# A change to a kernel

A Trainium2 kernel in raw Bass. Each change is traced through the code before it is run; then its result is given, and at the end why.

## The inputs

From the reference program:

~~~python
kernel_name = 'mk_adaln_attn_ffn_d1_seqx_r4_7b1700'
~~~

The reference program's inputs, by name, type and shape:

~~~text
x: float32 [64, 64, 256]
itok_B_0_2: int32 [64]
L0_cond_Wi0: float32 [5, 256, 1024]
L0_cond_Wi1: float32 [5, 256, 1024]
L0_cond_Wo: float32 [5, 1024, 256]
L0_cond_sWi0: float32 [256, 1024]
L0_cond_sWi1: float32 [256, 1024]
L0_cond_sWo: float32 [1024, 256]
L0_cond_g0: float32 [512, 256]
L0_cond_g1: float32 [256, 2]
L0_attn_Wq: float32 [256, 256]
L0_attn_bq: float32 [256]
L0_attn_Wk: float32 [256, 256]
L0_attn_bk: float32 [256]
L0_attn_Wv: float32 [256, 256]
L0_attn_bv: float32 [256]
L0_attn_Wo: float32 [256, 256]
L0_attn_bo: float32 [256]
L0_cond2_expert_wi: float32 [4, 256, 1024]
L0_cond2_expert_wo: float32 [4, 1024, 256]
L0_cond2_share_wi: float32 [3, 256, 1024]
L0_cond2_share_wo: float32 [3, 1024, 256]
L0_cond2_gate_vecs: float32 [3, 4]
L0_cond2_gate_w1: float32 [1024, 256]
L0_cond2_gate_w2: float32 [256, 4]
L0_ffn_rW1: float32 [256, 1024]
L0_ffn_rb1: float32 [1024]
L0_ffn_rW2: float32 [1024, 1024]
L0_ffn_rb2: float32 [1024]
L0_ffn_rW3: float32 [1024, 8]
L0_ffn_rb3: float32 [8]
L0_ffn_eW1: float32 [8, 256, 1024]
L0_ffn_eb1: float32 [8, 1024]
L0_ffn_eW2: float32 [8, 1024, 256]
L0_ffn_eb2: float32 [8, 256]
~~~

## The kernel

This version passes the check below. Parts that the changes do not touch are left out, as marked.

~~~python
import numpy as np
import concourse.bass as bass
from concourse import mybir
from contextlib import ExitStack
F32, F16, BF16, I32, U32 = (mybir.dt.float32, mybir.dt.float16, mybir.dt.bfloat16,
                            mybir.dt.int32, mybir.dt.uint32)
ALU = mybir.AluOpType
ACT = mybir.ActivationFunctionType
AX = mybir.AxisListType
ds = bass.ds
B, S, D, F = 64, 64, 256, 1024
NT = B * S
KC, FC = D // 128, F // 128
H, HD = 16, 16
TYPES, E2 = 3, 4
NE, CAP = 8, int(S / 8 * 1.25)
GB = 4
CH = GB * S
NCH = (B + TYPES * (GB - 1)) // GB
NTP = NT + CH
# ... lines 21 to 24 left out
NA = B // GB
# ... lines 26 to 28 left out
SX, SW = 4.0, 64.0
SH = SX * SW
SO = SH * SW
SY, SA = 16.0, 16.0
SQ = SY * SA
# ... lines 34 to 38 left out
C_EXP = 3
E_SHARE = ((12, 13), (1, 2), (11, 14))
# ... lines 41 to 48 left out
def build(nc, a):
    ctx = ExitStack()
    with ctx:
        def sb(name, shape, dt):
            return ctx.enter_context(nc.sbuf_tensor(name, shape, dt))
# ... lines 54 to 58 left out
        xh = sb("xh", [128, 2, KC, NTP], F16)
# ... lines 60 to 62 left out
        pidx = sb("pidx", [128, 1], F32)
        ident = sb("ident", [128, 128], F32)
        ident16 = sb("ident16", [128, 128], F16)
        identb = sb("identb", [128, 128], BF16)
        upper = sb("upper", [128, 128], F32)
        upperb = sb("upperb", [128, 128], BF16)
        causal = sb("causal", [128, 8, S], BF16)
        head_mask = sb("head_mask", [128, 8], F32)
        half_mask = sb("half_mask", [128, 2], F32)
        tbl = sb("tbl", [128, 148], I32)
        wab = sb("wab", [128, 2, 20], F32)
        small = sb("small", [128, 232], F32)
        gate_in = sb("gate_in", [128, 4, KC, B + GB], F32)
        gates = sb("gates", [128, B, 4], F32)
        bias = sb("bias", [128, 8 + 16 + 64], F32)
# ... lines 78 to 81 left out
        ps = ctx.enter_context(nc.psum_tensor("ps", [128, 8, 512], F32))
        def region(slot, nbytes, dt, at=0):
# ... lines 84 to 88 left out
        def attn_buf(nbytes, dt):
            v = region(ATTN_WORK, nbytes, dt, at[0])
            at[0] += nbytes
            assert at[0] <= 8 * SLOT * 2
            return v
        ex = attn_buf(2048, F32).rearrange("p (k n) -> p k n", k=KC)
        sh = attn_buf(2048, F32).rearrange("p (k n) -> p k n", k=KC)
        xin = attn_buf(2048, F32).rearrange("p (k n) -> p k n", k=KC)
        x1 = attn_buf(2048, F32).rearrange("p (k n) -> p k n", k=KC)
# ... lines 98 to 104 stand in the diff
        oh_ = attn_buf(2048, F16).rearrange("p (h k n) -> p h k n", h=2, k=KC)
        def vp(r, j):
# ... lines 107 to 110 left out
        mx = small[:, 0:32].rearrange("p (r n) -> p r n", r=2)
        sm = small[:, 32:64].rearrange("p (r n) -> p r n", r=2)
        rs = small[:, 64:96].rearrange("p (r n) -> p r n", r=2)
        h1 = region(H1_SLOT, 16384, F16).rearrange("p (f h n) -> p f h n", f=FC, h=2)
        h2 = region(H2_SLOT, 16384, F16).rearrange("p (f h n) -> p f h n", f=FC, h=2)
        zsrc = region(ZSRC_SLOT, 8192, F32).rearrange("p (j k n) -> p j k n", j=4, k=KC)
# ... lines 117 to 140 left out
        yo = misc[:, 3072:3584].rearrange("p (u b k n) -> p u b k n", u=2, b=2, k=KC)
        ab = bias[:, 0:8].rearrange("p (w k) -> p w k", w=4)
# ... lines 143 to 148 stand in the diff
        starts, nchunks = small[:, 216:219], small[:, 220:223]
        gsum, tmp3 = small[:, 224:227], small[:, 228:231]
        scr = misc[:, 256:512]
# ... lines 152 to 159 left out
        T_START, T_OFFC, T_OFFE, T_POS, T_PERM = 0, 20, 40, 64, 84
        cshare_d = scratch("cshare_d", [128, KC, NTP], F32)
        cexp_d = scratch("cexp_d", [128, KC, NTP], F32)
        x1_d = scratch("x1_d", [128, KC, NT], F32)
        src_d = [scratch(f"src{j}_d", [128, KC, NTP], F32) for j in range(4)]
        eout_d = scratch("eout_d", [NE * PER_E, 2 * D], F16)
        s = {n: sem(n) for n in (
            "iotas", "dve", "small_in", "bias_in", "type_oh", "order_mm", "batch_oh", "perm_mm", "pexp",
# ... lines 168 to 174 stand in the diff
            "w3_in", "w3",
            "oh", "pos_mm", "ssub", "sexp", "slot_oh", "zt_mm", "zt", "dp_mm", "xe_hi", "xe_lo", "ct_mm", "ct",
            "eb1", "eb2_in", "eb2", "m_mm", "m_t", "m_hi", "m_lo", "m_out", "ev", "eo_hi", "eo_lo", "eo_st0", "eo_st1", "eo_st2", "eo_st3",
            "fin_in0", "fin_in1", "fin_mm", "fin", "fin_st0", "fin_st1")}
        class FfnPass:
            def __init__(self, name, iters, n, gated, dynamic, two_experts, slots, need_w, out_d, feat):
# ... lines 181 to 184 left out
                self.l1, self.hi, self.h, self.l2, self.ev, self.feat_done, self.st = (
                    sem(f"{name}_{x}") for x in ("l1", "hi", "hidden", "l2", "evac", "feat", "store"))
# ... lines 187 to 201 left out
        ce = FfnPass("ce", NCH // 2, CH, True, True, False, C_EXP, 12, cexp_d, 0)
        es = [FfnPass(f"s{j}", B // 16, 512, False, False, False, E_SHARE[j], 14 + (0, 3, 5)[j], src_d[1 + j], 1 + j)
# ... lines 204 to 206 left out
        def before(p):
            return {"ce": cs, "s1": es[0], "s2": es[1], "ee": es[2]}.get(p.name)
        def w16(slot, part, col, width=128):
# ... lines 210 to 215 stand in the diff
            nc.gpsimd.iota(row[:, :], [[1, 128]], base=0, channel_multiplier=0,
                           allow_small_or_imprecise_dtypes=True).then_inc(s["iotas"], 1)
            nc.gpsimd.iota(pidx[:, :], [[1, 1]], base=0, channel_multiplier=1,
                           allow_small_or_imprecise_dtypes=True).then_inc(s["iotas"], 1)
            loads = [(a["c_swi0"], 0, SW, None), (a["c_swi1"], 1, SW, None), (a["c_swo"], 2, SW, None)]
# ... lines 221 to 232 left out
            loads += [(a["m_w1"][0], MOE_W[0][0], SW, (es[2].l2, 2 * es[2].iters)), (a["m_w2"][0], MOE_W[0][1], SW, None)]
            for e in range(1, NE):
                wait = (s["slot_oh"], 1) if e == 1 else (s["m_out"], 2 * (e - 1))
# ... lines 236 to 243 stand in the diff
                        pool.wait_ge(s["w_ready"], i)
                    fetch(i + 1)
                if wait is not None:
                    pool.wait_ge(*wait)
                st = wstage[:, i % 2, :]
                hi, lo = (arena[:, slot * SLOT + h * MAT:slot * SLOT + (h + 1) * MAT] for h in (0, 1))
                nc.gpsimd.tensor_scalar(st, st, scale, None, ALU.mult).then_inc(s["wchain"], 1)
                pool.wait_ge(s["wchain"], 2 * i + 1)
# ... lines 252 to 257 stand in the diff
            sp.dma_start(gate_vec, a["gv"].partition_broadcast(128)).then_inc(s["small_in"], 16)
            sp.dma_start(bias[:, :], a["bias"]).then_inc(s["bias_in"], 16)
# ... lines 260 to 264 left out
            def x_group(g, u, fresh=False):
# ... lines 266 to 268 left out
                for j in range(8):
                    load_x(xf[:, u, :, j * S:(j + 1) * S], g * 16 + (8 * u + j)).then_inc(s[f"x_in{u}"], 16)
# ... lines 271 to 306 left out
            def exsh(c):
                sp.dma_start(ex, cexp_d[:, :, ds(c * CH, CH)]).then_inc(s["exsh_in"], 16)
                sp.dma_start(sh, cshare_d[:, :, ds(c * CH, CH)]).then_inc(s["exsh_in"], 16)
# ... lines 310 to 325 stand in the diff
            sp.dma_start(misc[:, 4608:6656], a["e_g1"]).then_inc(s["gw_in"], 16)
            sp.dma_start(misc[:, 1024:1032], a["e_g2"]).then_inc(s["gw_in"], 16)
            sp.dma_start(misc[:, 2560:2624], a["r_w3"]).then_inc(s["w3_in"], 16)
            def z_load(k):
                for j in range(4):
                    sp.dma_start(zsrc[:, j, :, :], src_d[j][:, :, ds(k * CH, CH)]).then_inc(s["z_in"], 16)
# ... lines 332 to 344 left out
            with sp.Fori(0, NP // 2) as half_t:
                t = half_t * 2
                for u in range(2):
                    sp.wait_ge(s["fin"], t + (u + 1))
                    sp.wait_ge(s["tables"], 1)
                    for b2 in range(2):
                        b = sp.value_load(tbl[0:1, ds(t * 2 + (2 * u + b2 + T_PERM), 1)], min_val=0, max_val=B - 1)
                        sp.dma_start(a["out"][ds(b, 1)].rearrange("b p (k n) -> p (b k) n", k=KC),
                                     yo[:, u, b2, :, :]).then_inc(s[f"fin_st{u}"], 16)
# ... lines 354 to 356 left out
        def _(pe):
            mm = nc.tensor.matmul
            pe.wait_ge(s["type_oh"], 1)
            mm(ps[:, 0, 0:TYPES], ones[0:B, :], type_oh, start=True, stop=True)
            mm(ps[0:B, 1, 0:TYPES], upper[0:B, 0:B], type_oh, start=True, stop=True).then_inc(s["order_mm"], 1)
            pe.wait_ge(s["batch_oh"], 1)
            mm(ps[0:1, 2, 0:B], pidx[0:B, 0:1], batch_oh, start=True, stop=True).then_inc(s["perm_mm"], 1)
            def ffn(p):
                pe.wait_ge(s["w_ready"], p.need_w)
                if p is cs:
                    pe.wait_ge(s["tables"], 1)
# ... lines 368 to 374 stand in the diff
                def at_chunk(i, half):
                    if not p.dynamic:
                        return 0, (i * 2 + half) * 512
# ... lines 378 to 382 left out
                def weight(off, half, matrix, part, col):
# ... lines 384 to 386 left out
                    return arena[:, ds(off + base, 128)]
                def first(i, st, place):
                    half, f = divmod(st, FC)
# ... lines 390 to 395 stand in the diff
                            for n, (wp, xp) in enumerate(SPLIT):
                                last = mm(ps[:, bank, col:col + p.n], weight(off, half, g, wp, k * F + f * 128),
                                          xh[:, xp, k, ds(start, p.n)],
                                          start=(k == 0 and n == 0), stop=(k == KC - 1 and n == 2))
                    last.then_inc(p.l1, 1)
                def second(i, st, place):
# ... lines 402 to 407 stand in the diff
                            last = mm(ps[:, 4 + 2 * half + m, 0:p.n],
                                      weight(place[0], half, 2 if p.gated else 1, wp, f * D + m * 128),
                                      hid[:, st % 4, hp, 0:p.n], start=(f == 0 and n == 0),
                                      stop=(f == FC - 1 and n == 2))
                    if f == FC - 1:
                        last.then_inc(p.l2, 1)
# ... lines 414 to 450 left out
            def wide_products(dst, w, m, data):
                for k in range(KC):
                    for j, (wp, xp) in enumerate(SPLIT):
                        last = mm(dst, w16(ATTN_W, wp, (w * KC + k) * D + m * 128), data(xp, k),
                                  start=(k == 0 and j == 0), stop=(k == KC - 1 and j == 2))
# ... lines 456 to 494 stand in the diff
                                last = mm(ps[:, 6 + b // 2, (b % 2) * D:(b % 2 + 1) * D],
                                          yd[:, yp, k, b, :, :].rearrange("p r n -> p (r n)"),
                                          w16(ATTN_W, wp, (2 * KC + k) * D, D),
# ... lines 498 to 521 stand in the diff
            with pe.Fori(2, NA) as c:
                attn(c, True, True)
# ... lines 524 to 608 left out
            def expert_in(e, par, st):
                half, f = divmod(st, FC)
# ... lines 611 to 619 left out
            def expert_out(e, par, st):
                half, f = divmod(st, FC)
# ... lines 622 to 668 left out
        def _(act):
            fn = nc.scalar.activation
# ... lines 671 to 678 left out
            def ffn(p):
                def hidden(i, st):
                    act.wait_ge(p.l1, i * 16 + (st + 1))
                    bank, col = p.bank(st, 0)
# ... lines 683 to 688 left out
                def evacuate(i, half):
# ... lines 690 to 692 left out
                    if p.two_experts:
                        if half == 0:
# ... lines 695 to 697 left out
                            fn(outb[:, :, 0:p.n], ps[:, 4:6, 0:p.n], ACT.Copy,
                               scale=wab[:, 0, ds(i, 1)]).then_inc(p.ev, 1)
# ... lines 700 to 702 left out
                    fn(outb[:, :, 0:p.n], ps[:, 4 + 2 * half:6 + 2 * half, 0:p.n], ACT.Copy,
                       scale=1 / SO).then_inc(p.ev, 1)
# ... lines 705 to 718 left out
            def gate(turn):
                act.wait_ge(s["gsub"], turn)
                fn(gates[:, :, 0:2 * turn], gates[:, :, 0:2 * turn], ACT.Exp).then_inc(s["gexp"], 1)
            ffn(cs)
            ffn(ce)
            gate(1)
            def y_parts(c):
# ... lines 726 to 754 stand in the diff
                    last.then_inc(s["o_hi"], 1)
                if new:
                    act.wait_ge(s["v_mm"], c + 1)
                    for r in range(2):
                        for j in range(2):
# ... lines 760 to 777 stand in the diff
            gate(2)
            def z_parts(k):
                act.wait_ge(s["z_sum"], k + 1)
                act.wait_ge(ee.l2, 2 * ee.iters)
                fn(xh[:, 0, :, ds(k * CH, CH)], zsrc[:, 0, :, :], ACT.Copy, scale=SZ).then_inc(s["z_hi"], 1)
            def rhidden(c, st, fresh):
                act.wait_ge(s["r_mm"], c * 16 + (st + 1))
                if st < FC:
                    src, dst, b_, scale = ps[:, st % 4, :], h1[:, st, 0, :], rb1[:, st:st + 1], 1.0
                else:
                    fo = st - FC
                    src, dst, b_, scale = ps[:, 4 + fo % 2, :], h2[:, fo, 0, :], rb2[:, fo:fo + 1], 1 / SW
# ... lines 790 to 792 left out
                fn(dst, src, ACT.Relu, bias=b_, scale=scale).then_inc(s["r_hi"], 1)
# ... lines 794 to 819 left out
            def ehidden(e, st):
                half, f = divmod(st, FC)
# ... lines 822 to 867 left out
        def _(dve):
            v = nc.vector
            links = [0]
            def link(ins):
                ins.then_inc(s["dve"], 1)
                links[0] += 1
                dve.wait_ge(s["dve"], links[0])
# ... lines 875 to 898 left out
            p0, p1, start, typ, t_ = (scr[:, 96 + 20 * j:116 + 20 * j] for j in range(5))
# ... lines 900 to 917 left out
            def x_group(g, u):
                dve.wait_ge(s["x_hi"], g + 1)
                v.scalar_tensor_tensor(xh[:, 1, :, ds(g * 512, 512)], xf[:, u, :, :], SX, xh[:, 0, :, ds(g * 512, 512)],
                                       ALU.mult, ALU.subtract).then_inc(s["x_lo"], 1)
# ... lines 922 to 939 left out
            v.memset(upperb[0:64, 64:128], 0.0)
            link(v.tensor_scalar(half_mask[:, 1:2], pidx[:, 0:1], 64.0, None, ALU.is_ge))
            v.tensor_scalar(half_mask[:, 0:1], half_mask[:, 1:2], -1.0, 1.0, ALU.mult, ALU.add)
            link(v.scalar_tensor_tensor(gsum[:, 0:1], half_mask[:, 1:2], -64.0, pidx[:, 0:1], ALU.mult, ALU.add))
            link(v.tensor_scalar(scr[:, 0:64], row[:, 0:64], gsum[:, 0:1], MASKED, ALU.is_gt, ALU.mult))
            v.tensor_copy(causal[:, :, :], scr[:, 0:64].unsqueeze(1).to_broadcast([128, 8, S]))
# ... lines 946 to 952 stand in the diff
            def ffn(p):
                def hidden(i, st):
                    bank, col = p.bank(st, 1 if p.gated else 0)
                    src, n = ps[:, bank, col:col + p.n], i * 16 + (st + 1)
                    if p.gated:
# ... lines 958 to 960 left out
                        v.tensor_tensor(hid[:, st % 4, 1, 0:p.n], p.fbuf(st), hid[:, st % 4, 0, 0:p.n],
                                        ALU.subtract).then_inc(p.h, 1)
                    else:
                        dve.wait_ge(p.hi, n)
                        v.scalar_tensor_tensor(hid[:, st % 4, 1, 0:p.n], src, 0.0, hid[:, st % 4, 0, 0:p.n],
                                               ALU.max, ALU.subtract).then_inc(p.h, 1)
                def evacuate(i, half):
                    if p.two_experts:
                        if half == 0:
                            return
                        dve.wait_ge(p.l2, i * 2 + 2)
# ... lines 972 to 977 left out
                    nb = p.n // S
                    if p.dynamic:
                        c = i if p.two_experts else i * 2 + half
                        b0 = dve.value_load(tbl[0:1, ds(c + T_POS, 1)], min_val=0, max_val=B)
                    else:
                        b0 = (i * 2 + half) * nb
# ... lines 984 to 998 left out
            def gate(n_out, turn):
# ... lines 1000 to 1011 left out
                v.tensor_tensor(g, logits, over_j, ALU.subtract).then_inc(s["gsub"], 1)
# ... lines 1013 to 1016 left out
                dve.sem_inc(s["gates"], 1)
# ... lines 1018 to 1087 stand in the diff
                        last = v.scalar_tensor_tensor(oh_[:, 1, m, :], ps[:, 4, m * CH:(m + 1) * CH], ab[:, 2, m:m + 1],
                                                      oh_[:, 0, m, :], ALU.add, ALU.subtract)
                    last.then_inc(s["o_lo"], 1)
                if new:
                    dve.wait_ge(s["v_hi"], c + 1)
                    for r in range(2):
                        for j in range(2):
# ... lines 1095 to 1120 stand in the diff
            gate(4, 2)
            dve.wait_ge(s["w3_in"], 16)
            raw = misc[:, 2560:2624].rearrange("p (f e) -> p f e", f=FC)
            link(v.tensor_scalar(w3[:, 0, :, :], raw, SW, None, ALU.mult))
            v.scalar_tensor_tensor(w3[:, 1, :, :], raw, SW, w3[:, 0, :, :], ALU.mult, ALU.subtract).then_inc(s["w3"], 1)
# ... lines 1126 to 1132 stand in the diff
                                zsrc[:, 0:2, :, :].rearrange("p j k n -> p j (k n)"),
                                zsrc[:, 2:4, :, :].rearrange("p j k n -> p j (k n)"), ALU.add).then_inc(s["zchain"], 1)
                dve.wait_ge(s["zchain"], k * 2 + 2)
                v.tensor_tensor(zsrc[:, 0, :, :], zsrc[:, 0, :, :], zsrc[:, 1, :, :], ALU.add).then_inc(s["z_sum"], 1)
                dve.wait_ge(s["z_hi"], k + 1)
                cols = ds(k * CH, CH)
                v.scalar_tensor_tensor(xh[:, 1, :, cols], zsrc[:, 0, :, :], SZ, xh[:, 0, :, cols],
                                       ALU.mult, ALU.subtract).then_inc(s["z_lo"], 1)
            def logits(c):
                dve.wait_ge(s["l_mm"], c + 1)
                v.scalar_tensor_tensor(logit[:, ds(c * 4, 4), :], ps[:, 6, 0:4 * NE].rearrange("p (t e) -> p t e", t=4),
                                       1 / (SR * SW), rb3.unsqueeze(1).to_broadcast([128, 4, NE]),
                                       ALU.mult, ALU.add).then_inc(s["logit"], 1)
            def router(c, previous, more):
                for st in range(16):
                    dve.wait_ge(s["r_hi"], c * 16 + (st + 1))
                    dst = h1[:, st, :, :] if st < FC else h2[:, st - FC, :, :]
                    v.tensor_tensor(dst[:, 1, :], gt[:, (st % 2) * 512:(st % 2 + 1) * 512], dst[:, 0, :],
                                    ALU.subtract).then_inc(s["r_lo"], 1)
# ... lines 1152 to 1254 left out
def kernel(**inputs):
# ... lines 1256 to 1258 left out
    def rows(w):
# ... lines 1260 to 1291 left out
~~~

## The check

Each version is built for the chip and then run in the instruction-level simulator with its race detector on. The run must end, and the outputs must be finite and agree with the reference within bounds. A version can fail by a data race, a semaphore race, a deadlock, NaN or inf, wrong values, a read of memory that it has not written, or a refusal by the build. The simulator fills memory that was never written with NaN and refuses most reads of bytes that still belong to an earlier tile.

## Change 1, to the kernel above

~~~diff
--- before.py
+++ after.py
@@ -98,7 +98,7 @@
         yd = attn_buf(4096, F16).rearrange("p (h k b r n) -> p h k b r n", h=2, k=KC, b=GB, r=2)
         qh = attn_buf(2048, F16).rearrange("p (h k n) -> p h k n", h=2, k=KC)
         kh = attn_buf(2048, F16).rearrange("p (h k n) -> p h k n", h=2, k=KC)
-        kbd = attn_buf(16384, F16).rearrange("p (h m b n) -> p h m b n", h=2, m=KC, b=GB)
+        kbd = attn_buf(4096, F16).rearrange("p (h m b j n) -> p h m b j n", h=2, m=KC, b=GB, j=2)
         vbd = attn_buf(4096, F16).rearrange("p (h b c) -> p h b c", h=2, b=GB)
         prob = attn_buf(8192, F32).rearrange("p (r n) -> p r n", r=2)
         pt = attn_buf(8192, F16).rearrange("p (r h n) -> p r h n", r=2, h=2)
@@ -143,6 +143,7 @@
         rb1, rb2 = bias[:, 8:16], bias[:, 16:24]
         eb1 = bias[:, 24:88]
         rb3 = small[:, 96:104]
+        pair_mask = small[:, 112:114]
         eb1_now = small[:, 104:112]
         itok_i, itok_f, rank = small[0:B, 192:193].bitcast(I32), small[0:B, 193:194], small[0:B, 194:195]
         gate_vec, type_oh, cnt = small[:, 196:208], small[0:B, 208:211], small[:, 212:215]
@@ -168,7 +169,7 @@
             "tables", "consts",
             "w_in", "wchain", "w_ready", "x_in0", "x_in1", "x_hi", "x_lo",
             "gw_in", "grep", "ghid_mm", "ghid", "glog_mm", "gsub", "gexp", "gates",
-            "exsh_in", "y_mul", "y_sum", "y_hi", "y_lo", "y_dup", "qk_mm", "qk_hi", "qk_lo", "kbd", "s_mm",
+            "exsh_in", "y_mul", "y_sum", "y_hi", "y_lo", "qk_mm", "qk_hi", "qk_lo", "kbd", "s_mm",
             "mx", "sub", "exp", "norm", "p_ready", "t_mm", "pt_hi", "pt_lo", "pv_mm", "o_hi", "o_lo",
             "v_mm", "v_hi", "v_lo", "wo_mm", "xin_in", "xb", "x1", "x1_hi", "x1_lo", "x1_out",
             "z_in", "zchain", "z_sum", "z_hi", "z_lo", "r_mm", "r_t", "r_hi", "r_lo", "l_mm", "logit",
@@ -210,6 +211,13 @@
             lo = slot * SLOT + part * MAT + col
             return arena[:, lo:lo + width]
         SPLIT = ((0, 0), (0, 1), (1, 0))
+        y_twice = ex.rearrange("p k (b n) -> p (k b) n", b=GB).unsqueeze(2).to_broadcast([128, KC * GB, 2, S])
+        def heads(x):
+            return x.rearrange("p (h n) -> p h n", h=H)
+        def weighted(engine, buf, b0, nb, j):
+            b4 = buf.rearrange("p k (b n) -> p k b n", b=nb)
+            g = gates[:, ds(b0, nb), j:j + 1].rearrange("p b j -> p (b j)").unsqueeze(1).unsqueeze(3)
+            return engine.tensor_tensor(b4, b4, g.to_broadcast([128, KC, nb, S]), ALU.mult)
         block = ctx.enter_context(nc.Block())
         @block.gpsimd
         def _(pool):
@@ -236,8 +244,8 @@
                 loads += [(a["m_w1"][e], MOE_W[e % 2][0], SW, wait), (a["m_w2"][e], MOE_W[e % 2][1], SW, None)]
             def fetch(i):
                 pool.dma_start(wstage[:, i % 2, :], loads[i][0]).then_inc(s["w_in"], 16)
-            fetch(0)
-            for i, (_, slot, scale, wait) in enumerate(loads):
+            def cut_up(i):
+                _, slot, scale, wait = loads[i]
                 pool.wait_ge(s["w_in"], 16 * (i + 1))
                 if i + 1 < len(loads):
                     if i >= 1:
@@ -252,6 +260,32 @@
                 nc.gpsimd.tensor_copy(hi, st).then_inc(s["wchain"], 1)
                 pool.wait_ge(s["wchain"], 2 * i + 2)
                 nc.gpsimd.tensor_tensor(lo, st, hi, ALU.subtract).then_inc(s["w_ready"], 1)
+            fetch(0)
+            for i in range(17):
+                cut_up(i)
+            def y_make(c):
+                pool.wait_ge(s["exsh_in"], c * 32 + 32)
+                weighted(nc.gpsimd, ex, c * GB, GB, 0)
+                weighted(nc.gpsimd, sh, c * GB, GB, 1).then_inc(s["y_mul"], 1)
+                pool.wait_ge(s["y_mul"], c + 1)
+                nc.gpsimd.tensor_tensor(ex, ex, sh, ALU.add).then_inc(s["y_sum"], 1)
+            def normalise(c, r):
+                pool.wait_ge(s["norm"], c * 4 + (2 * r - 2))
+                p_ = heads(prob[:, r, :])
+                nc.gpsimd.tensor_tensor(p_, p_, rs[:, r, :].unsqueeze(2).to_broadcast([128, H, S]),
+                                        ALU.mult).then_inc(s["p_ready"], 1)
+            pool.wait_ge(s["gates"], 1)
+            y_make(0)
+            y_make(1)
+            with pool.Fori(1, NA - 1) as c:
+                y_make(c + 1)
+                normalise(c, 0)
+                normalise(c, 1)
+            for c in (NA - 1, NA):
+                normalise(c, 0)
+                normalise(c, 1)
+            for i in range(17, len(loads)):
+                cut_up(i)
         @block.sync
         def _(sp):
             sp.dma_start(itok_i, a["itok"]).then_inc(s["small_in"], 16)
@@ -310,16 +344,23 @@
             def xin_load(c):
                 for j in range(GB):
                     load_x(xin[:, :, j * S:(j + 1) * S], c * GB + j).then_inc(s["xin_in"], 16)
+            def x1_store(c):
+                sp.wait_ge(s["x1_lo"], c + 1)
+                sp.dma_start(x1_d[:, :, ds(c * CH, CH)], x1).then_inc(s["x1_out"], 16)
             exsh(0)
             xin_load(0)
-            with sp.Fori(0, NA - 1) as c:
-                sp.wait_ge(s["y_lo"], c + 1)
-                exsh(c + 1)
-                sp.wait_ge(s["x1_lo"], c + 1)
-                sp.dma_start(x1_d[:, :, ds(c * CH, CH)], x1).then_inc(s["x1_out"], 16)
-                xin_load(c + 1)
-            sp.wait_ge(s["x1_lo"], NA)
-            sp.dma_start(x1_d[:, :, NT - CH:NT], x1).then_inc(s["x1_out"], 16)
+            for c in range(1, 4):
+                sp.wait_ge(s["y_lo"], c)
+                exsh(c)
+            with sp.Fori(2, NA - 2) as c:
+                x1_store(c - 2)
+                xin_load(c - 1)
+                sp.wait_ge(s["y_lo"], c + 2)
+                exsh(c + 2)
+            for c in range(NA - 2, NA + 2):
+                x1_store(c - 2)
+                if c - 1 < NA:
+                    xin_load(c - 1)
             for p in es + [ee]:
                 stores(p)
             sp.wait_ge(s["gates"], 1)
@@ -368,7 +409,7 @@
                 if p is ce:
                     pe.wait_ge(s["consts"], 1)
                 if p is es[0]:
-                    pe.wait_ge(s["x1_lo"], NA)
+                    pe.wait_ge(s["pt_lo"], 4 * NA)
                 prev = before(p)
                 if prev is not None:
                     pe.wait_ge(prev.ev, prev.nev)
@@ -390,6 +431,8 @@
                     off, start = place
                     if p is cs and f == 0:
                         pe.wait_ge(s["x_lo"], i * 2 + (half + 1))
+                    if p is es[0] and f == 0:
+                        pe.wait_ge(s["x1_lo"], i * 4 + (2 * half + 2))
                     for g in range(2 if p.gated else 1):
                         bank, col = p.bank(st, g)
                         for k in range(KC):
@@ -402,6 +445,8 @@
                     half, f = divmod(st, FC)
                     if f == 0 and not (isinstance(i, int) and i == 0):
                         pe.wait_ge(p.ev, i * 2 + (half - 1))
+                    if p is es[0] and isinstance(i, int) and i == 0 and st == 0:
+                        pe.wait_ge(s["x1"], NA)
                     pe.wait_ge(p.h, i * 16 + (st + 1))
                     for m in range(2):
                         for n, (wp, hp) in enumerate(SPLIT):
@@ -456,39 +501,16 @@
                 return last
             def attn(c, new, old):
                 if new:
-                    pe.wait_ge(s["y_dup"], c + 1)
-                    if not isinstance(c, int) or c >= 2:
-                        pe.wait_ge(s["x1"], c - 1)
+                    pe.wait_ge(s["y_lo"], c + 1)
                     for w in range(2):
+                        if w == 1 and (not isinstance(c, int) or c >= 2):
+                            pe.wait_ge(s["x1"], c - 1)
                         for m in range(2):
                             last = wide_products(ps[:, 4 + w, m * CH:(m + 1) * CH], w, m,
                                                  lambda xp, k: yd[:, xp, k, :, 0, :])
-                    last.then_inc(s["qk_mm"], 1)
-                if old:
-                    pe.wait_ge(s["v_lo"], c)
-                    for r in range(2):
-                        pe.wait_ge(s["p_ready"], c * 2 + (r - 1))
-                        for hb in range(2):
-                            if r == 1:
-                                pe.wait_ge(s["pt_lo"], c * 4 + (hb - 3))
-                            for q in range(4):
-                                hp = hb * 4 + q
-                                last = nc.tensor.transpose(ps[:, 6 + hb, q * 128:(q + 1) * 128],
-                                                           prob[:, r, hp * 128:(hp + 1) * 128], ident[:, :])
-                            last.then_inc(s["t_mm"], 1)
-                    if new:
-                        pe.wait_ge(s["qk_lo"], c + 1)
-                    pe.wait_ge(s["pt_lo"], c * 4)
-                    for b in range(GB):
-                        r, b2 = divmod(b, 2)
-                        for hp in range(8):
-                            o, n0 = 32 * (hp % 4), (hp // 4) * CH + b * S
-                            for j, (vp, pp) in enumerate(SPLIT):
-                                col = hp * 128 + b2 * S
-                                last = mm(ps[o:o + 32, 4, n0:n0 + S], vbd[:, vp, b, hp * 32:(hp + 1) * 32],
-                                          pt[:, r, pp, col:col + S], start=(j == 0), stop=(j == 2))
-                    last.then_inc(s["pv_mm"], 1)
-                if new:
+                        last.then_inc(s["qk_mm"], 1)
+                    if old:
+                        pe.wait_ge(s["v_lo"], c)
                     for b in range(GB):
                         for k in range(KC):
                             for j, (yp, wp) in enumerate(SPLIT):
@@ -498,24 +520,55 @@
                                           start=(k == 0 and j == 0), stop=(k == KC - 1 and j == 2))
                     last.then_inc(s["v_mm"], 1)
                 if old:
-                    pe.wait_ge(s["o_lo"], c)
-                    if not new:
-                        pe.wait_ge(s["x1"], c - 1)
-                    for m in range(2):
-                        last = wide_products(ps[:, 5, m * CH:(m + 1) * CH], 3, m, lambda xp, k: oh_[:, xp, k, :])
-                    last.then_inc(s["wo_mm"], 1)
+                    for r in range(2):
+                        pe.wait_ge(s["p_ready"], c * 2 + (r - 1))
+                        for hb in range(2):
+                            for q in range(4):
+                                hp = hb * 4 + q
+                                last = nc.tensor.transpose(ps[:, 2 * r + hb, q * 128:(q + 1) * 128],
+                                                           prob[:, r, hp * 128:(hp + 1) * 128], ident[:, :])
+                            last.then_inc(s["t_mm"], 1)
+                    if new:
+                        pe.wait_ge(s["qk_lo"], c * 2 + 1)
+                    else:
+                        pe.wait_ge(s["v_lo"], c)
+                    for b in range(GB):
+                        r, b2 = divmod(b, 2)
+                        if b2 == 0:
+                            pe.wait_ge(s["pt_lo"], c * 4 + (2 * r - 2))
+                        for pair in range(8):
+                            g, m = divmod(pair, 2)
+                            hp, o, n0 = m * 4 + g, 32 * g, m * CH + b * S
+                            for j, (vp, pp) in enumerate(SPLIT):
+                                col = pair * 128 + b2 * S
+                                last = mm(ps[o:o + 32, 4, n0:n0 + S], vbd[:, vp, b, hp * 32:(hp + 1) * 32],
+                                          pt[:, r, pp, col:col + S], start=(j == 0), stop=(j == 2))
+                    last.then_inc(s["pv_mm"], 1)
                 if new:
                     pe.wait_ge(s["kbd"], c + 1)
                     for r in range(2):
                         for m in range(2):
                             for b2 in range(2):
-                                b = 2 * r + b2
+                                b, cols = 2 * r + b2, slice((2 * r + m) * 128, (2 * r + m + 1) * 128)
                                 for j, (kp, qp) in enumerate(SPLIT):
-                                    mm(ps[b2 * 64:b2 * 64 + 64, 2 * r + m, :], qh[:, qp, m, b * S:(b + 1) * S],
-                                       kbd[:, kp, m, b, :], start=(j == 0), stop=False, skip_group_check=True)
-                            last = mm(ps[:, 2 * r + m, :], identb[:, :], causal[:, :, :].rearrange("p h n -> p (h n)"),
-                                      start=False, stop=True, skip_group_check=True)
-                        last.then_inc(s["s_mm"], 1)
+                                    for g in range(4):
+                                        rows = slice(32 * g, 32 * g + 32)
+                                        mm(ps[b2 * 64:b2 * 64 + 64, g, cols], qh[rows, qp, m, b * S:(b + 1) * S],
+                                           kbd[rows, kp, m, b, :, :].rearrange("p j n -> p (j n)"),
+                                           start=(j == 0), stop=False, skip_group_check=True)
+                    for g in range(4):
+                        last = mm(ps[:, g, :], identb[:, :], causal[:, :, :].rearrange("p h n -> p (h n)"),
+                                  start=False, stop=True, skip_group_check=True)
+                    last.then_inc(s["s_mm"], 1)
+                if old:
+                    pe.wait_ge(s["o_lo"], c)
+                    if new:
+                        pe.wait_ge(s["qk_lo"], c * 2 + 2)
+                    else:
+                        pe.wait_ge(s["x1"], c - 1)
+                    for m in range(2):
+                        last = wide_products(ps[:, 5, m * CH:(m + 1) * CH], 3, m, lambda xp, k: oh_[:, xp, k, :])
+                    last.then_inc(s["wo_mm"], 1)
             pe.wait_ge(s["w_ready"], 15)
             attn(0, True, False)
             attn(1, True, True)
@@ -726,29 +779,32 @@
                 act.wait_ge(s["y_sum"], c + 1)
                 if not isinstance(c, int) or c > 0:
                     act.wait_ge(s["v_mm"], c)
-                fn(yd[:, 0, :, :, 0, :], ex.rearrange("p k (b n) -> p k b n", b=GB), ACT.Copy,
+                fn(yd[:, 0, :, :, :, :].rearrange("p k b r n -> p (k b) r n"), y_twice, ACT.Copy,
                    scale=SY).then_inc(s["y_hi"], 1)
-            def attn(c, new, old, more):
+            def attn(c, new, old, fin, more):
                 if old:
                     for r in range(2):
                         act.wait_ge(s["sub"], c * 2 + (r - 1))
                         fn(prob[:, r, :], prob[:, r, :], ACT.Exp, scale=0.25 / (SQ * SQ)).then_inc(s["exp"], 1)
+                if fin:
+                    act.wait_ge(s["x1"], c - 1)
+                    act.wait_ge(ce.l2, 2 * ce.iters)
+                    fn(xh[:, 0, :, ds((c - 2) * CH, CH)], x1, ACT.Copy, scale=SX).then_inc(s["x1_hi"], 1)
                 if new:
-                    act.wait_ge(s["qk_mm"], c + 1)
                     for w, dst in enumerate((qh, kh)):
+                        act.wait_ge(s["qk_mm"], c * 2 + (w + 1))
                         for m in range(KC):
                             last = fn(dst[:, 0, m, :], ps[:, 4 + w, m * CH:(m + 1) * CH], ACT.Identity,
                                       bias=ab[:, w, m:m + 1])
-                    last.then_inc(s["qk_hi"], 1)
+                        last.then_inc(s["qk_hi"], 1)
+                if more:
+                    y_parts(c + 1)
                 if old:
                     for r in range(2):
                         for hb in range(2):
                             act.wait_ge(s["t_mm"], c * 4 + (2 * r + hb - 3))
-                            fn(pt[:, r, 0, hb * 512:(hb + 1) * 512], ps[:, 6 + hb, :], ACT.Copy).then_inc(s["pt_hi"], 1)
-                    act.wait_ge(s["xin_in"], c * 64)
-                    for k in range(KC):
-                        last = fn(xin[:, k, :], xin[:, k, :], ACT.Identity, bias=ab[:, 3, k:k + 1])
-                    last.then_inc(s["xb"], 1)
+                            fn(pt[:, r, 0, hb * 512:(hb + 1) * 512], ps[:, 2 * r + hb, :], ACT.Copy
+                               ).then_inc(s["pt_hi"], 1)
                     act.wait_ge(s["pv_mm"], c)
                     for m in range(KC):
                         last = fn(oh_[:, 0, m, :], ps[:, 4, m * CH:(m + 1) * CH], ACT.Identity, bias=ab[:, 2, m:m + 1])
@@ -760,18 +816,18 @@
                             last = fn(vb(0, r, j), vp(r, j), ACT.Copy, scale=half_mask[:, j:j + 1])
                     last.then_inc(s["v_hi"], 1)
                 if old:
-                    act.wait_ge(s["x1"], c)
-                    act.wait_ge(ce.l2, 2 * ce.iters)
-                    fn(xh[:, 0, :, ds((c - 1) * CH, CH)], x1, ACT.Copy, scale=SX).then_inc(s["x1_hi"], 1)
-                if more:
-                    y_parts(c + 1)
+                    act.wait_ge(s["xin_in"], c * 64)
+                    for k in range(KC):
+                        last = fn(xin[:, k, :], xin[:, k, :], ACT.Identity, bias=ab[:, 3, k:k + 1])
+                    last.then_inc(s["xb"], 1)
             y_parts(0)
-            attn(0, True, False, True)
-            attn(1, True, True, True)
+            attn(0, True, False, False, True)
+            attn(1, True, True, False, True)
             with act.Fori(2, NA - 1) as c:
-                attn(c, True, True, True)
-            attn(NA - 1, True, True, False)
-            attn(NA, False, True, False)
+                attn(c, True, True, True, True)
+            attn(NA - 1, True, True, True, False)
+            attn(NA, False, True, True, False)
+            attn(NA + 1, False, False, True, False)
             for p in es:
                 ffn(p)
             ffn(ee)
@@ -946,7 +1002,8 @@
             link(v.tensor_scalar(t_[:, 0:8], row[:, 0:8], float(HD), pidx[:, 0:1], ALU.mult, ALU.subtract))
             v.tensor_scalar(typ[:, 0:8], t_[:, 0:8], -float(HD), None, ALU.is_gt)
             link(v.tensor_scalar(t_[:, 0:8], t_[:, 0:8], 0.0, None, ALU.is_le))
-            v.tensor_tensor(head_mask[:, :], t_[:, 0:8], typ[:, 0:8], ALU.mult)
+            link(v.tensor_tensor(head_mask[:, :], t_[:, 0:8], typ[:, 0:8], ALU.mult))
+            v.reduce_sum(pair_mask, head_mask[:, :].rearrange("p (g j) -> p j g", j=2), AX.X)
             dve.wait_ge(s["bias_in"], 32)
             v.tensor_scalar(bias[:, 0:6], bias[:, 0:6], SQ, None, ALU.mult)
             v.tensor_scalar(bias[:, 8:88], bias[:, 8:88], SR, None, ALU.mult).then_inc(s["consts"], 1)
@@ -1018,70 +1075,73 @@
             ffn(cs)
             ffn(ce)
             gate(2, 1)
-            def weighted(buf, b0, nb, j):
-                b4 = buf.rearrange("p k (b n) -> p k b n", b=nb)
-                g = gates[:, ds(b0, nb), j:j + 1].rearrange("p b j -> p (b j)").unsqueeze(1).unsqueeze(3)
-                return v.tensor_tensor(b4, b4, g.to_broadcast([128, KC, nb, S]), ALU.mult)
-            def y_make(c):
-                dve.wait_ge(s["exsh_in"], c * 32 + 32)
-                weighted(ex, c * GB, GB, 0)
-                weighted(sh, c * GB, GB, 1).then_inc(s["y_mul"], 1)
-                dve.wait_ge(s["y_mul"], c + 1)
-                v.tensor_tensor(ex, ex, sh, ALU.add).then_inc(s["y_sum"], 1)
+            def y_low(c):
                 dve.wait_ge(s["y_hi"], c + 1)
-                kb = lambda x: x.rearrange("p k b n -> p (k b) n")
-                v.scalar_tensor_tensor(kb(yd[:, 1, :, :, 0, :]), ex.rearrange("p k (b n) -> p (k b) n", b=GB), SY,
-                                       kb(yd[:, 0, :, :, 0, :]), ALU.mult, ALU.subtract).then_inc(s["y_lo"], 1)
-                v.tensor_copy(kb(yd[:, 0, :, :, 1, :]), kb(yd[:, 0, :, :, 0, :]))
-                dve.wait_ge(s["y_lo"], c + 1)
-                v.tensor_copy(kb(yd[:, 1, :, :, 1, :]), kb(yd[:, 1, :, :, 0, :])).then_inc(s["y_dup"], 1)
-            def heads(x):
-                return x.rearrange("p (h n) -> p h n", h=H)
+                two = yd[:, :, :, :, :, :].rearrange("p h k b r n -> p h (k b) r n")
+                for twice in range(2):
+                    last = v.scalar_tensor_tensor(two[:, 1, :, twice, :], ex.rearrange("p k (b n) -> p (k b) n", b=GB), SY,
+                                                  two[:, 0, :, twice, :], ALU.mult, ALU.subtract)
+                last.then_inc(s["y_lo"], 1)
             def softmax_shift(c, r):
-                dve.wait_ge(s["s_mm"], c * 2 + (r - 1))
-                sc = ps[:, 2 * r:2 * r + 2, :].rearrange("p a (h n) -> p (a h) n", n=S)
-                v.reduce_max(mx[:, r, :], sc, AX.X).then_inc(s["mx"], 1)
+                if r == 0:
+                    dve.wait_ge(s["s_mm"], c)
+                sc = ps[:, 0:4, r * 256:(r + 1) * 256].rearrange("p g (h n) -> p g h n", n=S)
+                by_g = lambda x: x.rearrange("p (g h) -> p g h", g=4)
+                v.reduce_max(by_g(mx[:, r, :]), sc, AX.X).then_inc(s["mx"], 1)
                 dve.wait_ge(s["mx"], c * 2 + (r - 1))
-                v.tensor_tensor(heads(prob[:, r, :]), sc, mx[:, r, :].unsqueeze(2).to_broadcast([128, H, S]),
+                v.tensor_tensor(prob[:, r, :].rearrange("p (g h n) -> p g h n", g=4, n=S), sc,
+                                by_g(mx[:, r, :]).unsqueeze(3).to_broadcast([128, 4, 4, S]),
                                 ALU.subtract).then_inc(s["sub"], 1)
-            def softmax_norm(c, r):
+            def softmax_sum(c, r):
                 dve.wait_ge(s["exp"], c * 2 + (r - 1))
-                p_ = heads(prob[:, r, :])
-                v.reduce_sum(sm[:, r, :], p_, AX.X).then_inc(s["norm"], 1)
+                v.reduce_sum(sm[:, r, :], heads(prob[:, r, :]), AX.X).then_inc(s["norm"], 1)
                 dve.wait_ge(s["norm"], c * 4 + (2 * r - 3))
                 v.reciprocal(rs[:, r, :], sm[:, r, :]).then_inc(s["norm"], 1)
-                dve.wait_ge(s["norm"], c * 4 + (2 * r - 2))
-                v.tensor_tensor(p_, p_, rs[:, r, :].unsqueeze(2).to_broadcast([128, H, S]),
-                                ALU.mult).then_inc(s["p_ready"], 1)
-            def attn(c, new, old, more):
+            def qk_low(c, w, dst):
+                dve.wait_ge(s["qk_hi"], c * 2 + (w + 1))
+                for m in range(KC):
+                    last = v.scalar_tensor_tensor(dst[:, 1, m, :], ps[:, 4 + w, m * CH:(m + 1) * CH],
+                                                  ab[:, w, m:m + 1], dst[:, 0, m, :], ALU.add, ALU.subtract)
+                last.then_inc(s["qk_lo"], 1)
+            def attn(c, new, old, fin, more):
                 if old:
                     softmax_shift(c, 0)
                     softmax_shift(c, 1)
+                if fin:
+                    dve.wait_ge(s["wo_mm"], c - 1)
+                    dve.wait_ge(s["xb"], c - 1)
+                    if not isinstance(c, int) or c >= 3:
+                        dve.wait_ge(s["x1_lo"], c - 2)
+                        dve.wait_ge(s["x1_out"], c * 16 - 32)
+                    v.scalar_tensor_tensor(x1.rearrange("p k n -> p (k n)"), ps[:, 5, :], 1 / (SQ * SA),
+                                           xin.rearrange("p k n -> p (k n)"), ALU.mult, ALU.add).then_inc(s["x1"], 1)
+                if old:
+                    softmax_sum(c, 0)
+                if fin:
+                    dve.wait_ge(s["x1_hi"], c - 1)
+                    cols = ds((c - 2) * CH, CH)
+                    v.scalar_tensor_tensor(xh[:, 1, :, cols], x1, SX, xh[:, 0, :, cols],
+                                           ALU.mult, ALU.subtract).then_inc(s["x1_lo"], 1)
                 if new:
-                    dve.wait_ge(s["qk_hi"], c + 1)
-                    for w, dst in enumerate((qh, kh)):
-                        for m in range(KC):
-                            last = v.scalar_tensor_tensor(dst[:, 1, m, :], ps[:, 4 + w, m * CH:(m + 1) * CH],
-                                                          ab[:, w, m:m + 1], dst[:, 0, m, :], ALU.add, ALU.subtract)
-                    last.then_inc(s["qk_lo"], 1)
+                    qk_low(c, 0, qh)
                 if old:
-                    softmax_norm(c, 0)
-                    softmax_norm(c, 1)
+                    softmax_sum(c, 1)
                 if new:
-                    dve.wait_ge(s["qk_lo"], c + 1)
-                    for part in range(2):
-                        for m in range(KC):
-                            for h in range(8):
-                                last = v.tensor_scalar(kbd[:, part, m, :, h * S:(h + 1) * S],
-                                                       kh[:, part, m, :].rearrange("p (b n) -> p b n", b=GB),
-                                                       head_mask[:, h:h + 1], None, ALU.mult)
+                    qk_low(c, 1, kh)
+                    dve.wait_ge(s["qk_lo"], c * 2 + 2)
+                    for j in range(2):
+                        last = v.tensor_scalar(kbd.rearrange("p h m b j n -> p (h m b) j n")[:, :, j, :],
+                                               kh.rearrange("p h k (b n) -> p (h k b) n", b=GB),
+                                               pair_mask[:, j:j + 1], None, ALU.mult)
                     last.then_inc(s["kbd"], 1)
+                if more:
+                    y_low(c + 1)
                 if old:
                     for r in range(2):
                         for hb in range(2):
                             dve.wait_ge(s["pt_hi"], c * 4 + (2 * r + hb - 3))
                             cols = slice(hb * 512, (hb + 1) * 512)
-                            v.tensor_tensor(pt[:, r, 1, cols], ps[:, 6 + hb, :], pt[:, r, 0, cols],
+                            v.tensor_tensor(pt[:, r, 1, cols], ps[:, 2 * r + hb, :], pt[:, r, 0, cols],
                                             ALU.subtract).then_inc(s["pt_lo"], 1)
                     dve.wait_ge(s["o_hi"], c)
                     for m in range(KC):
@@ -1095,26 +1155,14 @@
                             last = v.scalar_tensor_tensor(vb(1, r, j), vp(r, j), half_mask[:, j:j + 1], vb(0, r, j),
                                                           ALU.mult, ALU.subtract)
                     last.then_inc(s["v_lo"], 1)
-                if old:
-                    dve.wait_ge(s["wo_mm"], c)
-                    dve.wait_ge(s["xb"], c)
-                    if not isinstance(c, int) or c >= 2:
-                        dve.wait_ge(s["x1_out"], c * 16 - 16)
-                    v.scalar_tensor_tensor(x1.rearrange("p k n -> p (k n)"), ps[:, 5, :], 1 / (SQ * SA),
-                                           xin.rearrange("p k n -> p (k n)"), ALU.mult, ALU.add).then_inc(s["x1"], 1)
-                    dve.wait_ge(s["x1_hi"], c)
-                    cols = ds((c - 1) * CH, CH)
-                    v.scalar_tensor_tensor(xh[:, 1, :, cols], x1, SX, xh[:, 0, :, cols],
-                                           ALU.mult, ALU.subtract).then_inc(s["x1_lo"], 1)
-                if more:
-                    y_make(c + 1)
-            y_make(0)
-            attn(0, True, False, True)
-            attn(1, True, True, True)
+            y_low(0)
+            attn(0, True, False, False, True)
+            attn(1, True, True, False, True)
             with dve.Fori(2, NA - 1) as c:
-                attn(c, True, True, True)
-            attn(NA - 1, True, True, False)
-            attn(NA, False, True, False)
+                attn(c, True, True, True, True)
+            attn(NA - 1, True, True, True, False)
+            attn(NA, False, True, True, False)
+            attn(NA + 1, False, False, True, False)
             for p in es:
                 ffn(p)
             ffn(ee)
@@ -1126,7 +1174,7 @@
             def z_make(k):
                 dve.wait_ge(s["z_in"], k * 64 + 64)
                 for j in range(4):
-                    last = weighted(zsrc[:, j, :, :], k * GB, GB, j)
+                    last = weighted(v, zsrc[:, j, :, :], k * GB, GB, j)
                 last.then_inc(s["zchain"], 1)
                 dve.wait_ge(s["zchain"], k * 2 + 1)
                 v.tensor_tensor(zsrc[:, 0:2, :, :].rearrange("p j k n -> p j (k n)"),
~~~

### Trace

1. Hunks in order.
- `kbd` shrinks from 16384 to 4096 bytes, shape (h m b j n).
- `pair_mask = small[:, 112:114]` is new.
- Semaphore `y_dup` goes.
- `y_twice`, `heads` and `weighted` become shared helpers.
- Pool: `cut_up(i)` for 17 loads, then `y_make` and `normalise`, then the other loads.
- SP: `x1_store` is two chunks behind, `exsh` ahead.
- PE ffn(es[0]): waits become `pt_lo`, `x1_lo` per chunk, and `x1`.
- PE attn: q and k are counted separately, v moves earlier, transposes go to banks 0-3, scores become 32-row products over banks 0-3, and wo goes last.
- ACT: `yd` is written doubled, and x1_hi moves to a `fin` stage.
- DVE: `pair_mask`, `y_low`, softmax over four banks, `kbd` by parity, and x1 in `fin`.
- `z_make` passes `v` to `weighted`.

2. `kbd` size: 2·2·4·2·64 F16 = 2048 elements = 4096 bytes, which matches. Later attention buffers move down, so the total shrinks.

3. `pair_mask`: `head_mask` is 1 for 16h <= p < 16h+16. Its producer is now inside `link(...)`, so `reduce_sum` reads finished data. The view "p (g j) -> p j g" sums heads of one parity. Output is [128,2] F32. A later DVE instruction carries `consts`, and ce's PE work waits for it before attention. Whether another name uses small 112:114 lies in lines left out.

4. Does the Pool queue deadlock? Trip c=1: `y_make(2)` waits `exsh_in` 96. `exsh(2)` waits `y_lo` 2, given by `y_low(1)` in DVE attn(0), which does not need `normalise(1)`. `normalise(1,0)` waits `norm` 2 and `normalise(1,1)` waits 4. DVE gives 1,2 for r=0 and 3,4 for r=1. The last loop trip, c=14, makes chunk 15, and NA-1 and NA follow for normalising. Closed by `for c in (NA - 1, NA)`. The load waits below index 17 are left out.

5. Pool operands are SBUF only: `ex`, `sh`, `gates`, `prob`, `rs`. The add waits for `y_mul`, which follows both products. `gates` is announced by `dve.sem_inc(s["gates"], 1)`; the write before it is not printed.

6. SP with NA=16: exsh 0, then 1 to 3, then c+2 for c=2..13, giving 4..15. Stores are 0..11 in the loop and 12..15 after. xin loads are 1..12 in the loop and 13, 14, 15 after. The store of chunk 0 waits `x1_lo` 1, from DVE attn(2). DVE at c=3 waits `x1_out` 16 before overwriting x1. Counts agree.

7. `yd` reuse: `y_parts(c+1)` waits `v_mm` c+1, and PE issues v before the transposes. DVE `y_low(c+1)` waits `y_hi` c+2. PE waits `y_lo`, which follows both copies on DVE. `y_twice` is [128,8,2,64], equal to the merged output view. Removing `y_dup` leaves no unannounced copy.

8. Banks 4 and 5: q in bank 4 is released by `qk_lo` 2c+1 before pv, k in bank 5 by 2c+2 before wo. The next k waits `x1` c-1; for c=2 that is 1, from DVE `fin`. The next q follows `o_lo` c. Banks 6/7 are guarded by `v_lo` c. At c=16 wo waits `x1` 15, given by that iteration's `fin`.

9. Do r=0 transposes into banks 0 and 1 destroy r=1 scores there? `p_ready` for r=0 needs the reciprocal on DVE, which comes after both `softmax_shift` calls. DVE is strict FIFO, and both `mx` and `sub` for r=1 precede that sum. The scores are consumed first. The next scores follow `pt_lo` 4c. Closed.

10. The y path and `pt_lo`: DVE does `kbd`, then `y_low(c+1)`, then `pt_lo`. ACT does qk_hi, y_parts, pt_hi. PE reaches v before `p_ready`. No cycle. vbd is rewritten after `pv_mm` c, and qh after `qk_mm` 2c+1, which follows the earlier score products in PE order.

11. ffn(es[0]): `x1_lo` demands i*4+2*half+2; i=0 gives 2 and 4, i=3 gives 14 and 16 = NA. Banks 4-7 wait `x1` NA. The counts fit.

12. Head mapping: row group g of chunk m holds heads 8m+2g+j. Scores go to bank g, columns (2r+m)*128+j*64. Softmax takes `r * 256` columns of each bank, so prob has pair 2g+m. PV uses `g, m = divmod(pair, 2)` and `hp = m*4+g`. The permutation is consistent.

13. Score accumulation, chunk 0, bank g=0. The products use `start=(j == 0), stop=False`, with `cols` of 128 columns. For r=0, m=0, b2=0, the j=0 product writes partitions 0-63, columns 0-127, with start, and j=1,2 add. b2=1 does this in partitions 64-127, different quadrants. Then r=0, m=1 starts a group at columns 128-255 of the same bank and quadrants.

14. What does that second start do to columns 0-127? The Trainium skill's PSUM page states that a `first_mm` product clears written bits over the whole 2 KiB bank in the quadrants it touches, leaving the data. Columns 0-127 keep their scores but lose their bits. The starts at columns 256 and 384 repeat this for 128-255 and 256-383. After r=1, m=1 only columns 384-511 have bits set.

15. Does anything add to the earlier columns? Yes: `mm(ps[:, g, :], identb[:, :], causal..., start=False, stop=True, skip_group_check=True)` covers all 512 columns. Where the bit is clear it overwrites. Columns 0-383 therefore receive the mask alone and lose QK; only 384-511 get score plus mask. Both partition halves and every g behave alike. The old form had one 512-column group per bank, so each start cleared only bits its own product set again. `skip_group_check=True` silences a group check here and does not restore bits.

16. Consequence: for r=0 (columns 0-255), all heads have zero or MASKED scores; for r=1 the m=0 half does too. Softmax becomes uniform over allowed keys. Everything stays finite, and every byte has been written. Three quarters of the head/batch scores are dropped, and the error flows through wo into x1 and out. The size against the bound depends on inputs not printed, yet uniform attention is far from rounding error.

17. Ranking: the written-bit loss is certain on every schedule, from attn(0) on. The semaphore counts traced show no race or cycle, and no operand shows a build refusal. Remaining doubt lies in how large the error is and in unseen lines. The forecast is finite but wrong output values.

Verdict before the run: it gives wrong values (chance of passing: 22 in 100).

### Result

The version passed the check.

## Why change 1 passed

A near version failed with a data race:

~~~text
PsumBankConflict: PSUM bank conflict (core 0): DVE READ(ps) and the earlier PE WRITE(ps) both use PSUM bank 0, partitions 0-31, and nothing orders them: the earlier instruction is PE instruction #3908 and engine DVE is only synchronized with PE instructions through #3859.
Prior Instruction I-8088 :  PE Matmult out=[dt.float32@ps_set+256:[[4096, 128], [1, 256]]] in=[dt.bfloat16@causal_set:[[256, 128], [1, 256]], dt.bfloat16@identb_set:[[128, 128], [1, 128]]] start_tensor_calc=False stop_tensor_calc=True tile_size=(128, 128) tile_position=(0, 0) 
[cut]
~~~

From that version to this one:

~~~diff
--- before.py
+++ after.py
@@ -67,5 +67,5 @@
         upper = sb("upper", [128, 128], F32)
         upperb = sb("upperb", [128, 128], BF16)
-        causal = sb("causal", [128, 4, S], BF16)
+        causal = sb("causal", [128, 8, S], BF16)
         head_mask = sb("head_mask", [128, 8], F32)
         half_mask = sb("half_mask", [128, 2], F32)
@@ -557,9 +557,8 @@
                                            kbd[rows, kp, m, b, :, :].rearrange("p j n -> p (j n)"),
                                            start=(j == 0), stop=False, skip_group_check=True)
-                        for g in range(4):
-                            last = mm(ps[:, g, r * 256:(r + 1) * 256], identb[:, :],
-                                      causal[:, :, :].rearrange("p h n -> p (h n)"),
-                                      start=False, stop=True, skip_group_check=True)
-                        last.then_inc(s["s_mm"], 1)
+                    for g in range(4):
+                        last = mm(ps[:, g, :], identb[:, :], causal[:, :, :].rearrange("p h n -> p (h n)"),
+                                  start=False, stop=True, skip_group_check=True)
+                    last.then_inc(s["s_mm"], 1)
                 if old:
                     pe.wait_ge(s["o_lo"], c)
@@ -1000,5 +999,5 @@
             link(v.scalar_tensor_tensor(gsum[:, 0:1], half_mask[:, 1:2], -64.0, pidx[:, 0:1], ALU.mult, ALU.add))
             link(v.tensor_scalar(scr[:, 0:64], row[:, 0:64], gsum[:, 0:1], MASKED, ALU.is_gt, ALU.mult))
-            v.tensor_copy(causal[:, :, :], scr[:, 0:64].unsqueeze(1).to_broadcast([128, 4, S]))
+            v.tensor_copy(causal[:, :, :], scr[:, 0:64].unsqueeze(1).to_broadcast([128, 8, S]))
             link(v.tensor_scalar(t_[:, 0:8], row[:, 0:8], float(HD), pidx[:, 0:1], ALU.mult, ALU.subtract))
             v.tensor_scalar(typ[:, 0:8], t_[:, 0:8], -float(HD), None, ALU.is_gt)
@@ -1085,5 +1084,6 @@
                 last.then_inc(s["y_lo"], 1)
             def softmax_shift(c, r):
-                dve.wait_ge(s["s_mm"], c * 2 + (r - 1))
+                if r == 0:
+                    dve.wait_ge(s["s_mm"], c)
                 sc = ps[:, 0:4, r * 256:(r + 1) * 256].rearrange("p g (h n) -> p g h n", n=S)
                 by_g = lambda x: x.rearrange("p (g h) -> p g h", g=4)
~~~

All scores share banks 0-3: `ps[b2 * 64:b2 * 64 + 64, g, cols]` puts the r=0 half in columns 0-255 and the r=1 half in 256-511 of each bank. The easiest break is DVE reading r=0 while PE still writes r=1. Disjoint columns do not help: the Trainium skill's PSUM page guards by bank and quadrant, and the message works the same way.

The near version incremented `s_mm` once per r, and DVE waited for `c * 2 + (r - 1)`. Its first softmax read could start while PE wrote the second half. The message names such a write, `ps_set+256` with 256 columns from `causal_set`, against a DVE read of bank 0, partitions 0-31. The reader is likely the r=0 `reduce_max` or subtraction.

Here one mask product per bank covers both halves, and one `last.then_inc(s["s_mm"], 1)` follows all four. DVE waits for `c` before r=0, and r=1 is behind it on the same queue. In the other direction, `p_ready` holds the transposes until after both shifts, and `pt_lo` 4c holds the next scores until the transposed banks have been read.

The partial-bank starts did not fail the check. The run does not show whether the simulator keeps the other columns' bits or the bounds absorb the loss.

The trace in hindsight. Steps 14 to 16 produced the wrong forecast. From `start=(j == 0)` on 128 columns they applied the PSUM page's whole-bank clearing, and called it "certain on every schedule" in step 17. That reading of the page is sound, and by it the mask product would overwrite columns 0-383 on a chip. The pass does not refute that; not run on a chip. What went unchecked was whether the simulator clears bits that widely and whether the error exceeds the bounds; step 16 conceded that the size against the bound was unknown, and step 17 called only the bit loss certain and kept that doubt, yet the verdict still forecast wrong values at 22 in 100. The page and the result do not fit together unless one of those two explains it.

The place no step visited is the `s_mm` count. Step 9 covered transposes against scores, but not DVE's score reads against PE's score writes in the same banks. `if r == 0:` with `dve.wait_ge(s["s_mm"], c)` and the single increment after the g loop close it: attn(0) gives 1 and DVE attn(1) waits for 1. The other counts hold on recount.

To carry over. When score halves that had separate PSUM banks are laid side by side in the same banks, check that the reader's wait covers the last write to each bank, not only to its columns. Check separately whether each partial-bank start leaves the written bits that a later start=False product needs.
